# Layer-0 mixing moved to fp32 64x64 tiled matmuls on double-buffered x, with a new batch layout, unrolled PE and SP loops and a reordered VectorE step

A Trainium2 kernel in raw Bass, reviewed for correctness before it was run.

## The reference

~~~python
import numpy as np
import jax
import jax.numpy as jnp
def _softmax(x, axis=-1):
    return jax.nn.softmax(x, axis=axis)
def _gelu(x):
    return jax.nn.gelu(x, approximate=True)
def _silu(x):
    return jax.nn.silu(x)
def _sigmoid(x):
    return jax.nn.sigmoid(x)
def _layernorm(x, axis=-1, eps=1e-05):
    m = jnp.mean(x, axis=axis, keepdims=True)
    v = jnp.var(x, axis=axis, keepdims=True)
    return (x - m) / jnp.sqrt(v + eps)
def _scatter_add(tgt, idx, src, axis=0):
    return tgt.at[idx].add(src)
def _segment_sum(src, seg, n):
    return jax.ops.segment_sum(src, seg, n)
kernel_name = 'mk_adj_resnorm_d2_adj_r2_678535'
def setup_inputs(seed: int=0):
    np.random.seed(seed)
    _w = jnp.asarray
    def _rec_inputs():
        import jax
        import jax.numpy as jnp
        _gk = jax.random.key(seed)
        x = -9.229e-05 + 0.9999 * jax.random.normal(jax.random.fold_in(_gk, 1), (128, 64, 512), jnp.float32)
        _a = jax.random.bernoulli(jax.random.fold_in(_gk, 2), 0.0625, (64, 64))
        _a = jnp.logical_or(_a, jnp.swapaxes(_a, -1, -2))
        _a = jnp.logical_or(_a, jnp.eye(64, dtype=bool))
        _af = _a.astype(jnp.float32)
        adj = _af
        return (x, adj)
    x, adj = _rec_inputs()
    def _L0_gnn_setup():
        import jax, jax.numpy as jnp
        import numpy as np
        DIM = 199
        K_HOP = 3
        def _khop_support(n, k):
            A = np.eye(n, dtype=np.float64)
            idx = np.arange(n)
            A[idx, (idx + 1) % n] = 1.0
            A[(idx + 1) % n, idx] = 1.0
            S = np.linalg.matrix_power(A, k)
            return (S > 0).astype(np.float32)
        key = jax.random.key(seed)
        kx, kk = jax.random.split(key)
        batch, n, f = (128, DIM, 512)
        x = jax.random.normal(kx, (batch, n, f), dtype=jnp.float32)
        support = jnp.asarray(_khop_support(n, K_HOP))
        limit = float(np.sqrt(6.0 / (n + n)))
        kernel = jax.random.uniform(kk, (n, n), minval=-limit, maxval=limit, dtype=jnp.float32)
        bias = jnp.zeros((f,), dtype=jnp.float32)
        return {'x': x, 'support': support, 'kernel': kernel, 'bias': bias}
    _L0_gnn_all = _L0_gnn_setup()
    _L0_gnn_in = {k: v for k, v in _L0_gnn_all.items() if k in ('bias',)}
    del _L0_gnn_all
    def _L1_gnn_setup():
        import jax, jax.numpy as jnp
        import numpy as np
        EPS = 1e-08
        def _row_stochastic_causal(A, causal_mask):
            A = A * causal_mask
            deg = jnp.maximum(A.sum(axis=-1, keepdims=True), EPS)
            return A / deg
        key = jax.random.key(seed)
        k = jax.random.split(key, 5)
        B, N, D = (4, 1024, 512)
        s = 1.0 / np.sqrt(D)
        h = jax.random.normal(k[0], (B, N, D), dtype=jnp.float32)
        W_lang = jax.random.normal(k[1], (D, D), dtype=jnp.float32) * s
        W_grav = jax.random.normal(k[2], (D, D), dtype=jnp.float32) * s
        W_V = jax.random.normal(k[3], (D, D), dtype=jnp.float32) * s
        W_O = jax.random.normal(k[4], (D, D), dtype=jnp.float32) * s
        causal_mask = jnp.tril(jnp.ones((N, N), dtype=jnp.float32))
        gate_logit = jnp.zeros((), jnp.float32)
        log_sigma = jnp.zeros((), jnp.float32)
        return {'h': h, 'causal_mask': causal_mask, 'W_lang': W_lang, 'W_grav': W_grav, 'W_V': W_V, 'W_O': W_O, 'gate_logit': gate_logit, 'log_sigma': log_sigma}
    _L1_gnn_all = _L1_gnn_setup()
    _L1_gnn_in = {k: v for k, v in _L1_gnn_all.items() if k in ('W_lang', 'W_grav', 'W_V', 'W_O', 'gate_logit', 'log_sigma')}
    del _L1_gnn_all
    return {'x': x, 'adj': adj, 'L0_gnn_bias': _L0_gnn_in['bias'], 'L1_gnn_W_lang': _L1_gnn_in['W_lang'], 'L1_gnn_W_grav': _L1_gnn_in['W_grav'], 'L1_gnn_W_V': _L1_gnn_in['W_V'], 'L1_gnn_W_O': _L1_gnn_in['W_O'], 'L1_gnn_gate_logit': _L1_gnn_in['gate_logit'], 'L1_gnn_log_sigma': _L1_gnn_in['log_sigma']}
def reference(x, adj, L0_gnn_bias, L1_gnn_W_lang, L1_gnn_W_grav, L1_gnn_W_V, L1_gnn_W_O, L1_gnn_gate_logit, L1_gnn_log_sigma):
    import jax
    import jax.numpy as jnp
    def _L0_gnn_ref(x, support, kernel, bias):
        import jax, jax.numpy as jnp
        import numpy as np
        DIM = 199
        K_HOP = 3
        def _khop_support(n, k):
            A = np.eye(n, dtype=np.float64)
            idx = np.arange(n)
            A[idx, (idx + 1) % n] = 1.0
            A[(idx + 1) % n, idx] = 1.0
            S = np.linalg.matrix_power(A, k)
            return (S > 0).astype(np.float32)
        W = support * kernel
        out = jnp.einsum('bnf,nm->bmf', x, W)
        out = out + bias
        return out
    def _L1_gnn_ref(h, causal_mask, W_lang, W_grav, W_V, W_O, gate_logit, log_sigma):
        import jax, jax.numpy as jnp
        import numpy as np
        EPS = 1e-08
        def _row_stochastic_causal(A, causal_mask):
            A = A * causal_mask
            deg = jnp.maximum(A.sum(axis=-1, keepdims=True), EPS)
            return A / deg
        z_l = jnp.einsum('bnd,ed->bne', h, W_lang)
        z_g = jnp.einsum('bnd,ed->bne', h, W_grav)
        v = jnp.einsum('bnd,ed->bne', h, W_V)
        N = h.shape[-2]
        not_eye = 1.0 - jnp.eye(N, dtype=h.dtype)
        zn = z_l / jnp.maximum(jnp.linalg.norm(z_l, axis=-1, keepdims=True), EPS)
        A_l = jnp.maximum(jnp.einsum('bnd,bmd->bnm', zn, zn), 0.0) * not_eye
        sq = jnp.sum(z_g * z_g, axis=-1, keepdims=True)
        d2 = jnp.maximum(sq + jnp.swapaxes(sq, -1, -2) - 2.0 * jnp.einsum('bnd,bmd->bnm', z_g, z_g), 0.0)
        sigma = jnp.exp(log_sigma)
        A_g = jnp.exp(-d2 / (2.0 * sigma * sigma)) * not_eye
        K_l = _row_stochastic_causal(A_l, causal_mask)
        K_g = _row_stochastic_causal(A_g, causal_mask)
        w_l = jax.nn.sigmoid(gate_logit)
        K = w_l * K_l + (1.0 - w_l) * K_g
        out = jnp.einsum('bnm,bmd->bnd', K, v)
        return jnp.einsum('bnd,ed->bne', out, W_O)
    x = _layernorm(x + _L0_gnn_ref(x, adj, adj, L0_gnn_bias), axis=-1)
    x = _layernorm(x + _L1_gnn_ref(x, adj, L1_gnn_W_lang, L1_gnn_W_grav, L1_gnn_W_V, L1_gnn_W_O, L1_gnn_gate_logit, L1_gnn_log_sigma), axis=-1)
    return x
_drawn_inputs = setup_inputs
def setup_inputs(seed=0):
    import zlib
    import numpy as np
    out = dict(_drawn_inputs(seed))
    spreads = {'L0_gnn_bias': (0.0, 0.1)}
    factors = {}
    for name, (base, spread) in spreads.items():
        noise = np.random.default_rng([zlib.crc32(name.encode()), seed]).standard_normal(out[name].shape)
        drawn = base * np.exp(spread * noise) if base else spread * noise
        out[name] = jnp.asarray(drawn.astype(out[name].dtype))
    for name, factor in factors.items():
        out[name] = (out[name] * factor).astype(out[name].dtype)
    return out
~~~

## The kernel before

This version passed the check below.

Parts that the change does not touch are left out, as marked.

~~~python
import concourse.bass as bass
from concourse import mybir
from contextlib import ExitStack
def bass_two_layer_graph_resnorm(
    nc: bass.Bass,
    x: bass.AP,
    adj: bass.AP,
    bias: bass.AP,
    w_lang: bass.AP,
    w_grav: bass.AP,
    w_v: bass.AP,
    w_o: bass.AP,
    gate_logit: bass.AP,
    log_sigma: bass.AP,
    out: bass.AP,
):
    fp32 = mybir.dt.float32
    fp32r = mybir.dt.float32r
    ALU = mybir.AluOpType
    ACT = mybir.ActivationFunctionType
    B, N, D = x.shape
    R = 128
    NP = 4
    NG = B * N // (R * NP)
    DC = D // R
    GT = NP * R
    LN_EPS = 1e-5
    EPS = 1e-8
    L, G = 0, 1
    NBLK = DC * (DC + 1) // 2
    ROW_AT = [i * DC - i * (i - 1) // 2 for i in range(DC)]
    PROJ = [(L, 3), (L, 0), (L, 2), (L, 1), (G, 3), (G, 0), (G, 2), (G, 1)] + [("u", p) for p in range(NP)]
    NPROJ = len(PROJ)
    WARM_UP = 27
    NRING = 3
    NSETUP = 2 * DC + 2 * DC
    assert NG % 2 == 0 and NPROJ % NRING == 0
    def ring_of(k):
        return (NSETUP + k) % NRING
    x_v = x.rearrange("(g p b) n f -> g (b n) p f", p=NP, b=2)
    out_v = out.rearrange("(g p b) n f -> g (b n) p f", p=NP, b=2)
    ctx = ExitStack()
    with ctx:
        def sb(name, shape, dt=fp32):
            return ctx.enter_context(nc.sbuf_tensor(name, shape, dt))
        def pb(name):
            return ctx.enter_context(nc.psum_tensor(name, [R, 512], fp32))
        def sem(name):
            return ctx.enter_context(nc.semaphore(name))
        ident = sb("ident", [R, R])
        off_diag = sb("off_diag", [R, R])
        adj_bd = sb("adj_bd", [R, R])
        mask = sb("mask", [R, R])
        mix = sb("mix", [R, R])
        mix_hi = sb("mix_hi", [R, R], fp32r)
        mix_lo = sb("mix_lo", [R, R], fp32r)
        bias_bc = sb("bias_bc", [R, D])
        gates = sb("gates", [R, 2])
        gate_e = sb("gate_e", [R, 2])
        gate_t = sb("gate_t", [R, 4])
        inv_2s2 = sb("inv_2s2", [R, 1])
        mixw = sb("mixw", [R, 4])
        pow_neg_half = sb("pow_neg_half", [R, 2])
        T_hi = [sb(f"T_hi{s}", [R, NBLK, R], fp32r) for s in (L, G)]
        T_lo = [sb(f"T_lo{s}", [R, NBLK, R], fp32r) for s in (L, G)]
        M_hi = sb("M_hi", [R, DC, D], fp32r)
        M_lo = sb("M_lo", [R, DC, D], fp32r)
        x_sb = sb("x_sb", [R, NP, D])
        x_hi = sb("x_hi", [R, NP, D], fp32r)
        x_lo = sb("x_lo", [R, NP, D], fp32r)
        h_sb = [sb(f"h_sb{i}", [R, NP, D]) for i in range(2)]
        hT_hi = [sb(f"hT_hi{i}", [R, DC, GT], fp32r) for i in range(2)]
        hT_lo = [sb(f"hT_lo{i}", [R, DC, GT], fp32r) for i in range(2)]
        yT_hi = sb("yT_hi", [R, DC, 2, GT], fp32r)
        yT_lo = sb("yT_lo", [R, DC, 2, GT], fp32r)
        u_hi = sb("u_hi", [R, NP, D], fp32r)
        u_lo = sb("u_lo", [R, NP, D], fp32r)
        P_sb = [sb(f"P_sb{q}", [R, 2, 2, R]) for q in range(2)]
        diag_scr = sb("diag_scr", [R, 4, R])
# ... lines 80 to 108 left out
        z_nb = sb("z_nb", [R, NP])
        o_sb = sb("o_sb", [R, NP, D])
        w_raw = [sb("w_raw", [R, DC, D]), o_sb, h_sb[1]]
        yT_w = [t[:, :, :, :].rearrange("p a s t -> p (a s t)") for t in (yT_hi, yT_lo)]
        def half(view, k):
            return view[:, k * DC * D:(k + 1) * DC * D].rearrange("p (c d) -> p c d", c=DC)
        W_hi = [half(yT_w[0], 0), half(yT_w[0], 1), u_hi[:, :, :], hT_hi[1][:, :, :]]
        W_lo = [half(yT_w[1], 0), half(yT_w[1], 1), u_lo[:, :, :], hT_lo[1][:, :, :]]
        ring = [pb(f"ring{i}") for i in range(NRING)]
        bank_x = pb("bank_x")
        bank_k = pb("bank_k")
        bank_p = pb("bank_p")
        bank_pt = pb("bank_pt")
        bank_r = pb("bank_r")
        hT_banks = [bank_x, bank_k, bank_pt, bank_r]
        p_ps = bank_p[:, :].rearrange("r (p s c) -> r p s c", p=2, s=2)
        last_p_ps = bank_x[:, :].rearrange("r (p s c) -> r p s c", p=2, s=2)
        pt_ps = bank_pt[:, :].rearrange("r (p s c) -> r p s c", p=2, s=2)
        row_ps = bank_r[:, 0:2 * R].rearrange("r (p c) -> r p c", p=2)
        kt_ps = bank_pt[:, 0:2 * R].rearrange("r (p c) -> r p c", p=2)
        last_kt_ps = bank_p[:, 0:2 * R].rearrange("r (p c) -> r p c", p=2)
        w_loaded = [sem(f"w_loaded{i}") for i in range(4)]
        adj_zeroed = sem("adj_zeroed")
# ... lines 132 to 135 left out
        pow_ready = sem("pow_ready")
        mix_steps = sem("mix_steps")
        gate_exp = sem("gate_exp")
        gate_steps = sem("gate_steps")
        w_hi_done = sem("w_hi_done")
        w_lo_done = sem("w_lo_done")
        setup_done = sem("setup_done")
        setup_hi = sem("setup_hi")
        setup_split = sem("setup_split")
        x0_loaded = [sem(f"x0_loaded{c}") for c in range(2)]
        x_loaded = sem("x_loaded")
        x0_hi_done = sem("x0_hi_done")
        x_hi_done = sem("x_hi_done")
        x_lo_done = sem("x_lo_done")
        l0_done = sem("l0_done")
        y_added = sem("y_added")
        y_counted = sem("y_counted")
        y_stats = sem("y_stats")
        y_ve_done = sem("y_ve_done")
        y_rs_done = sem("y_rs_done")
        y_scale = sem("y_scale")
        h_ready = sem("h_ready")
        hT_done = sem("hT_done")
# ... lines 159 to 191 left out
        z_rs_done = sem("z_rs_done")
        z_scale = sem("z_scale")
        o_ready = sem("o_ready")
        o_last_ready = sem("o_last_ready")
        stored = [sem(f"stored{p}") for p in range(NP)]
        block = ctx.enter_context(nc.Block())
        def p_bank(g, q):
            return last_p_ps if isinstance(g, int) and g == NG - 1 and q else p_ps
        def out_rows(g):
            return x_sb if isinstance(g, int) and g == NG - 1 else o_sb
        def kt_bank(g):
            return last_kt_ps if isinstance(g, int) and g == NG - 1 else kt_ps
        def parts(hi, lo, hi2, lo2):
            return [(hi, hi2), (hi, lo2), (lo, hi2)]
        def settle(engine):
            engine.nop(nofuse=True)
        @block.sync
        def _(sp):
            sp.dma_start(x_sb[:, 0:2, :], x_v[0][:, 0:2, :]).then_inc(x0_loaded[0], 16)
            sp.wait_ge(adj_zeroed, 1)
            for b in range(2):
                s = slice(b * N, (b + 1) * N)
                sp.dma_start(adj_bd[s, s], adj).then_inc(adj_loaded, 16)
            sp.dma_start(w_raw[0][:, :, :], w_lang.rearrange("(c p) d -> p c d", p=R)).then_inc(w_loaded[0], 16)
            sp.dma_start(bias_bc[:, :], bias.partition_broadcast(R)).then_inc(bias_loaded, 16)
            sp.dma_start(x_sb[:, 2:4, :], x_v[0][:, 2:4, :]).then_inc(x0_loaded[1], 16)
            sp.dma_start(gates[:, 0:1], gate_logit.partition_broadcast(R)).then_inc(gates_loaded, 16)
            sp.dma_start(gates[:, 1:2], log_sigma.partition_broadcast(R)).then_inc(gates_loaded, 16)
            for i, w in ((1, w_grav), (2, w_v)):
                sp.dma_start(w_raw[i][:, :, :], w.rearrange("(c p) d -> p c d", p=R)).then_inc(w_loaded[i], 16)
            sp.wait_ge(w_lo_done, DC)
            sp.dma_start(w_raw[0][:, :, :], w_o.rearrange("(c p) d -> p c d", p=R)).then_inc(w_loaded[3], 16)
            sp.wait_ge(x_lo_done, NP)
            sp.dma_start(x_sb[:, :, :], x_v[1]).then_inc(x_loaded, 16)
            def load(g):
                sp.wait_ge(x_lo_done, NP * g)
                sp.dma_start(x_sb[:, :, :], x_v[g]).then_inc(x_loaded, 16)
            def store(g):
                for p in range(NP):
                    if isinstance(g, int) and g == NG - 1 and p == NP - 1:
                        sp.wait_ge(o_last_ready, 1)
                    else:
                        sp.wait_ge(o_ready, NP * g + p + 1)
                    sp.dma_start(out_v[g][:, p, :], out_rows(g)[:, p, :]).then_inc(stored[p], 16)
            load(2)
            with sp.Fori(1, NG - 2, 1) as g:
                load(g + 2)
                store(g - 1)
            store(NG - 3)
            store(NG - 2)
            store(NG - 1)
            for p in range(NP):
                sp.wait_ge(stored[p], 16 * NG)
        @block.tensor
        def _(pe):
            def layer0(g, q):
                duo = (2 * q, 2 * q + 1)
                pe.wait_ge(x_lo_done, NP * g + 2 * q + 2)
                if q:
                    pe.wait_ge(y_added, NP * g + 2)
                elif not (isinstance(g, int) and g < 2):
                    pe.wait_ge(p_copied, 2 * g - 2)
                for n, (w, r) in enumerate(parts(mix_hi, mix_lo, x_hi, x_lo)):
                    for p in duo:
                        last = pe.matmul((bank_x, bank_p)[p % 2][:, :], w[:, :], r[:, p, :], start=n == 0, stop=n == 2)
                        if n == 2:
                            last.then_inc(l0_done, 1)
            def transpose_h(g, par, p):
                pe.wait_ge(h_ready, NP * g + p + 1)
                if p == 0:
                    pe.wait_ge(y_added, NP * g + 3)
                elif isinstance(g, int) and g < 2:
                    pass
                elif p == 2:
                    pe.wait_ge(kt_split, 2 * g - 2)
                else:
                    pe.wait_ge(z_added, NP * g - NP)
                for c in range(DC):
                    s = slice(c * R, (c + 1) * R)
                    last = pe.transpose(hT_banks[p][:, s], h_sb[par][:, p, s], ident[:, :])
                last.then_inc(hT_done, 1)
            def project(g, par, k):
                kind, j = PROJ[k]
                if k == 0:
                    pe.wait_ge(hT_split, NP * g + NP)
                if isinstance(g, int) and g == 0 and k < NRING:
                    pe.wait_ge(setup_split, NSETUP - NRING + 1 + k)
                else:
                    pe.wait_ge(proj_split, NPROJ * g + k - NRING + 1)
                bank = ring[ring_of(k)]
                if kind == "u":
                    s = slice(j * R, (j + 1) * R)
                    terms = [(a[:, i, s], b[:, i, :]) for i in range(DC)
                             for a, b in parts(hT_hi[par], hT_lo[par], M_hi, M_lo)]
                else:
                    terms = [(a[:, ROW_AT[i] + j - i, :], b[:, i, :]) for i in range(j + 1)
                             for a, b in parts(T_hi[kind], T_lo[kind], hT_hi[par], hT_lo[par])]
                for n, (a, b) in enumerate(terms):
                    last = pe.matmul(bank[:, :], a, b, start=n == 0, stop=n == len(terms) - 1)
                last.then_inc(proj_done, 1)
            def gram(g, par, q):
                pe.wait_ge(proj_split, NPROJ * g + 2 * DC)
                if isinstance(g, int) and g == NG - 1:
                    if not q:
                        pe.wait_ge(p_copied, 2 * g)
                elif q:
                    pe.wait_ge(p_copied, 2 * g + q)
                else:
                    pe.wait_ge(y_added, NP * g + 2 * NP)
                for pp in range(2):
                    s = slice((2 * q + pp) * R, (2 * q + pp + 1) * R)
                    terms = [(a[:, i, s], b[:, i, :, s]) for i in range(DC)
                             for a, b in parts(hT_hi[par], hT_lo[par], yT_hi, yT_lo)]
                    for n, (a, b) in enumerate(terms):
                        last = pe.matmul(p_bank(g, q)[:, pp, :, :], a, b, start=n == 0, stop=n == len(terms) - 1)
                last.then_inc(gram_done, 1)
# ... lines 308 to 322 left out
            def transpose_k(g, q):
                pe.wait_ge(k_done, 2 * g + q + 1)
                if not (isinstance(g, int) and g == NG - 1):
                    pe.wait_ge(s2_done, 2 * g + 2)
                if q:
# ... lines 328 to 331 left out
            def apply_k(g, p):
                pe.wait_ge(kt_split, 2 * g + p // 2 + 1)
                pe.wait_ge(proj_split, NPROJ * g + 2 * DC + p + 1)
                if p == 1:
                    pe.wait_ge(x0_done, 2 * g + 2)
                elif p >= 2:
                    pe.wait_ge(z_added, NP * g + p - 1)
                bank = (bank_k, bank_r)[p % 2]
                for n, (a, b) in enumerate(parts(KT_hi[p // 2], KT_lo[p // 2], u_hi, u_lo)):
                    last = pe.matmul(bank[:, :], a[:, p % 2, :], b[:, p, :], start=n == 0, stop=n == 2)
                last.then_inc(ku_done, 1)
            def step(g, par, tail=True):
                project(g, par, 0)
                if tail:
# ... lines 346 to 360 left out
                if tail:
                    transpose_k(g - 1, 1)
                layer0(g + 1, 0)
                project(g, par, 8)
                if tail:
                    apply_k(g - 1, 2)
                    apply_k(g - 1, 3)
                layer0(g + 1, 1)
                project(g, par, 9)
                project(g, par, 10)
# ... lines 371 to 377 left out
            at = 0
            def setup(cols, terms, split_by=None, split_before=0):
                nonlocal at
                if at >= NRING:
                    pe.wait_ge(setup_split, at - NRING + 1)
                for n, (a, b) in enumerate(terms):
                    if split_by is not None and n % 3 == 0:
                        pe.wait_ge(split_by, split_before + n // 3 + 1)
                    last = pe.matmul(ring[at % NRING][:, 0:cols], a, b, start=n == 0, stop=n == len(terms) - 1)
                last.then_inc(setup_done, 1)
                at += 1
            pe.wait_ge(ident_ready, 2)
            for _ in range(WARM_UP):
                pe.transpose(bank_r[:, 0:R], ident[:, :], ident[:, :])
            pe.wait_ge(mix_steps, 5)
            for s in (L, G):
                layer0(0, s)
                for i in range(DC):
                    setup(D - i * R, [(a[:, e, i * R:(i + 1) * R], b[:, e, i * R:D]) for e in range(DC)
                                      for a, b in parts(W_hi[s], W_lo[s], W_hi[s], W_lo[s])],
                          w_lo_done if i == 0 else None, DC * s)
            pe.wait_ge(w_loaded[3], 16)
            for e in range(DC):
                if e == NRING:
# ... lines 402 to 408 left out
            for p in range(1, NP):
                transpose_h(0, 0, p)
            pe.wait_ge(w_lo_done, 3 * DC)
            for i in range(DC):
                setup(D, [(a[:, e, i * R:(i + 1) * R], b[:, e, :]) for e in range(DC)
                          for a, b in parts(W_hi[2], W_lo[2], W_hi[3], W_lo[3])],
                      setup_split if i == 0 else None, 2 * DC)
            step(0, 0, tail=False)
            step(1, 1)
            with pe.Fori(2, NG - 2, 2) as g:
                step(g, 0)
                step(g + 1, 1)
            step(NG - 2, 0)
            g = NG - 1
            project(g, 1, 0)
            transpose_p(g - 1, 0)
            project(g, 1, 1)
            project(g, 1, 2)
            project(g, 1, 3)
# ... lines 428 to 454 left out
        def proj_dst(k, which):
            kind, j = PROJ[k]
            if kind == "u":
                return (u_hi, u_lo)[which][:, j, :]
            return (yT_hi, yT_lo)[which][:, j, kind, :]
        @block.scalar
        def _(act):
            def copy(dst, src, scale=1.0):
                return act.activation(dst, src, ACT.Copy, scale=scale)
            def split_x(g, c):
                if c == 0:
                    act.wait_ge(x_loaded, 16 * g)
                    act.wait_ge(l0_done, NP * g)
                s = slice(2 * c, 2 * c + 2)
                copy(x_hi[:, s, :], x_sb[:, s, :]).then_inc(x_hi_done, 1)
            def split_x0(c):
                act.wait_ge(x0_loaded[c], 16)
                for p in (2 * c, 2 * c + 1):
                    copy(x_hi[:, p, :], x_sb[:, p, :]).then_inc(x0_hi_done, 1)
            def normalise_h(g, par, p):
                act.wait_ge(y_scale, 2 * g + p // 2 + 1)
                act.activation(h_sb[par][:, p, :], h_sb[par][:, p, :], ACT.Identity, scale=y_rs[:, p:p + 1],
                               bias=y_nb[:, p:p + 1]).then_inc(h_ready, 1)
            def hi_hT(g, par, p):
                act.wait_ge(hT_done, NP * g + p + 1)
                copy(hT_hi[par][:, :, p * R:(p + 1) * R],
                     hT_banks[p][:, :].rearrange("p (c r) -> p c r", c=DC)).then_inc(hT_hi_done, 1)
            def hi_proj(g, k):
                act.wait_ge(proj_done, NPROJ * g + k + 1)
                copy(proj_dst(k, 0), ring[ring_of(k)][:, :]).then_inc(proj_hi, 1)
            def copy_p(g, q):
                act.wait_ge(gram_done, 2 * g + q + 1)
                if not (isinstance(g, int) and g == 0):
                    act.wait_ge(s2_done, 2 * g + q - 1)
                copy(P_sb[q][:, :, :, :], p_bank(g, q)).then_inc(p_copied, 1)
            def exp_g(g, q):
                act.wait_ge(s2_done, 2 * g + q + 1)
                act.activation(E_g[:, :, :], S2[:, :, G, :], ACT.Exp, scale=inv_2s2[:, 0:1]).then_inc(exp_done, 1)
            def scale_l(g, q):
                act.wait_ge(coef_done, 2 * g + q + 1)
                for pp in range(2):
                    last = act.activation(K_l[:, pp, :], X_l[:, pp, :], ACT.Copy, scale=coef[:, pp:pp + 1])
                last.then_inc(kl_done, 1)
            def hi_kt(g, q):
                act.wait_ge(kt_done, 2 * g + q + 1)
                copy(KT_hi[q][:, :, :], kt_bank(g)).then_inc(kt_hi_done, 1)
            def normalise_out(g, p):
                act.wait_ge(z_scale, 2 * g + p // 2 + 1)
                act.activation(out_rows(g)[:, p, :], out_rows(g)[:, p, :], ACT.Identity, scale=z_rs[:, p:p + 1],
                               bias=z_nb[:, p:p + 1]).then_inc(o_ready, 1)
            def step(g, par, tail=True):
                split_x(g + 1, 0)
                split_x(g + 1, 1)
                hi_proj(g, 0)
                hi_proj(g, 1)
                if tail:
                    exp_g(g - 1, 0)
                hi_proj(g, 2)
                if tail:
                    scale_l(g - 1, 0)
                hi_proj(g, 3)
                if tail:
# ... lines 517 to 546 left out
            def hi_weight(i):
                act.wait_ge(w_loaded[i], 16)
                for c in range(DC):
                    copy(W_hi[i][:, c, :], w_raw[i][:, c, :]).then_inc(w_hi_done, 1)
            def hi_row(s, i):
                at = DC * s + i
                act.wait_ge(setup_done, at + 1)
                bank = ring[at % NRING]
                last = copy(T_hi[s][:, ROW_AT[i], :], bank[:, 0:R])
                if i < DC - 1:
                    last = copy(T_hi[s][:, ROW_AT[i] + 1:ROW_AT[i] + DC - i, :],
                                bank[:, R:D - i * R].rearrange("p (b c) -> p b c", c=R), scale=2.0)
                last.then_inc(setup_hi, 1)
            split_x0(0)
            hi_weight(0)
            split_x0(1)
            act.wait_ge(gates_loaded, 32)
            act.activation(gate_e[:, 0:1], gates[:, 0:1], ACT.Exp, scale=-1.0)
            act.activation(gate_e[:, 1:2], gates[:, 1:2], ACT.Exp).then_inc(gate_exp, 1)
            hi_row(L, 0)
            hi_weight(1)
            for i in range(1, DC):
                hi_row(L, i)
            normalise_h(0, 0, 0)
            normalise_h(0, 0, 1)
# ... lines 572 to 576 left out
            def hi_value(dst, at):
                for i in range(DC):
                    act.wait_ge(setup_done, at + i + 1)
                    copy(dst[:, i, :], ring[(at + i) % NRING][:, :]).then_inc(setup_hi, 1)
            hi_value(W_hi[3], 2 * DC)
            for p in range(NP):
# ... lines 583 to 585 left out
            step(1, 1)
            with act.Fori(2, NG - 2, 2) as g:
                step(g, 0)
                step(g + 1, 1)
            step(NG - 2, 0)
            g = NG - 1
            hi_proj(g, 0)
            hi_proj(g, 1)
# ... lines 594 to 624 left out
        def _(dve):
            def add_y(g, par, q):
                for p in (2 * q, 2 * q + 1):
                    dve.wait_ge(l0_done, NP * g + p + 1)
                    dve.tensor_tensor(h_sb[par][:, p, :], (bank_x, bank_p)[p % 2][:, :], bias_bc[:, :],
                                      ALU.add).then_inc(y_added, 1)
            def count_y(g, par, q):
                duo = (2 * q, 2 * q + 1)
                for p in duo:
                    dve.wait_ge(y_added, NP * g + p + 1)
# ... lines 635 to 640 left out
            def lo_hT(g, par, p):
                dve.wait_ge(hT_hi_done, NP * g + p + 1)
                s = slice(p * R, (p + 1) * R)
                dve.tensor_tensor(hT_lo[par][:, :, s], hT_banks[p][:, :].rearrange("p (c r) -> p c r", c=DC),
                                  hT_hi[par][:, :, s], ALU.subtract).then_inc(hT_split, 1)
            def lo_proj(g, k):
                dve.wait_ge(proj_hi, NPROJ * g + k + 1)
                dve.tensor_tensor(proj_dst(k, 1), ring[ring_of(k)][:, :], proj_dst(k, 0),
                                  ALU.subtract).then_inc(proj_split, 1)
            def diagonals(g, q):
                dve.wait_ge(p_copied, 2 * g + q + 1)
                if q:
# ... lines 653 to 706 left out
            def lo_kt(g, q):
                dve.wait_ge(kt_hi_done, 2 * g + q + 1)
                dve.tensor_tensor(KT_lo[q][:, :, :], kt_bank(g), KT_hi[q][:, :, :], ALU.subtract).then_inc(kt_split, 1)
            def add_z_pair(g, par, p):
                dve.wait_ge(ku_done, NP * g + p + 1)
                if not (isinstance(g, int) and g in (0, NG - 1)):
                    dve.wait_ge(stored[p], 16 * g)
                dve.tensor_tensor(out_rows(g)[:, p, :], (bank_k, bank_r)[p % 2][:, :], h_sb[par][:, p, :],
                                  ALU.add).then_inc(z_added, 1)
            def count_z_pair(g, p):
                dve.wait_ge(z_added, NP * g + p + 1)
                dve.bn_stats(z_bn[:, p, :], out_rows(g)[:, p, :]).then_inc(z_counted, 1)
            def gather_z(g, q):
                dve.wait_ge(z_counted, NP * g + 2 * q + 2)
                if isinstance(g, int) and g == NG - 1:
                    dve.wait_ge(z_scale, 2 * g - 1 + q)
                settle(dve)
# ... lines 724 to 733 left out
            def step(g, par, tail=True):
                if tail:
                    diagonals(g - 1, 1)
                lo_proj(g, 0)
                if tail:
# ... lines 739 to 762 left out
                count_y(g + 1, 1 - par, 0)
                lo_proj(g, 8)
                if tail:
                    add_z(g - 1, 1 - par, 1)
                    count_z(g - 1, 1)
                add_y(g + 1, 1 - par, 1)
                count_y(g + 1, 1 - par, 1)
                lo_proj(g, 9)
                lo_proj(g, 10)
                diagonals(g, 0)
                lo_hT(g + 1, 1 - par, 0)
                lo_hT(g + 1, 1 - par, 1)
                lo_proj(g, 11)
                lo_hT(g + 1, 1 - par, 2)
                lo_hT(g + 1, 1 - par, 3)
            dve.wait_ge(ident_ready, 2)
            dve.tensor_scalar(off_diag[:, :], ident[:, :], -1.0, 1.0, ALU.mult, ALU.add).then_inc(mix_steps, 1)
            dve.wait_ge(adj_loaded, 32)
            dve.tensor_tensor(mix[:, :], adj_bd[:, :], adj_bd[:, :], ALU.mult).then_inc(mix_steps, 1)
            dve.wait_ge(mix_steps, 2)
            dve.tensor_tensor(mix[:, :], mix[:, :], ident[:, :], ALU.add).then_inc(mix_steps, 1)
            dve.wait_ge(mix_steps, 3)
            dve.tensor_copy(mix_hi[:, :], mix[:, :]).then_inc(mix_steps, 1)
            dve.wait_ge(mix_steps, 4)
            dve.tensor_tensor(mix_lo[:, :], mix[:, :], mix_hi[:, :], ALU.subtract).then_inc(mix_steps, 1)
            def lo_weight(i, first, end):
                for c in range(first, end):
                    dve.wait_ge(w_hi_done, DC * i + c + 1)
                    dve.tensor_tensor(W_lo[i][:, c, :], w_raw[i][:, c, :], W_hi[i][:, c, :],
                                      ALU.subtract).then_inc(w_lo_done, 1)
            def lo_row(s, i):
                at = DC * s + i
                dve.wait_ge(setup_hi, at + 1)
                bank = ring[at % NRING]
                first = ROW_AT[i]
                last = dve.tensor_tensor(T_lo[s][:, first, :], bank[:, 0:R], T_hi[s][:, first, :], ALU.subtract)
                if i < DC - 1:
                    b = slice(first + 1, first + DC - i)
                    last = dve.scalar_tensor_tensor(
                        T_lo[s][:, b, :], bank[:, R:D - i * R].rearrange("p (b c) -> p b c", c=R), 2.0,
                        T_hi[s][:, b, :], ALU.mult, ALU.subtract)
                last.then_inc(setup_split, 1)
            def split_x0(c):
                for p in (2 * c, 2 * c + 1):
                    dve.wait_ge(x0_hi_done, p + 1)
                    dve.tensor_tensor(x_lo[:, p, :], x_sb[:, p, :], x_hi[:, p, :], ALU.subtract).then_inc(x_lo_done, 1)
            split_x0(0)
            dve.tensor_tensor(mask[:, :], adj_bd[:, :], off_diag[:, :], ALU.mult).then_inc(mix_steps, 1)
            lo_weight(0, 0, DC)
            split_x0(1)
            dve.wait_ge(bias_loaded, 16)
            add_y(0, 0, 0)
            lo_row(L, 0)
            count_y(0, 0, 0)
            lo_weight(1, 0, 2)
            lo_row(L, 1)
            lo_weight(1, 2, DC)
            lo_row(L, 2)
            lo_row(L, 3)
# ... lines 822 to 838 left out
            def lo_value(hi, lo, at):
                for i in range(DC):
                    dve.wait_ge(setup_hi, at + i + 1)
                    dve.tensor_tensor(lo[:, i, :], ring[(at + i) % NRING][:, :], hi[:, i, :],
                                      ALU.subtract).then_inc(setup_split, 1)
            lo_value(W_hi[3], W_lo[3], 2 * DC)
            for p in range(NP):
# ... lines 846 to 848 left out
            step(1, 1)
            with dve.Fori(2, NG - 2, 2) as g:
                step(g, 0)
                step(g + 1, 1)
            step(NG - 2, 0)
            g = NG - 1
            diagonals(g - 1, 1)
            lo_proj(g, 0)
            similarities(g - 1, 0)
# ... lines 858 to 873 left out
            count_z(g - 1, 0)
            diagonals(g, 0)
            count_z_pair(g - 1, 2)
            add_p(g, 0)
            diagonals(g, 1)
            weigh(g, 0)
            coefficients(g, 0)
# ... lines 881 to 900 left out
            count_z_pair(g, 3)
            gather_z(g, 1)
            dve.wait_ge(z_scale, 2 * g + 2)
            settle(dve)
            last_rows = out_rows(g)[:, NP - 1, :]
            dve.tensor_scalar(last_rows, last_rows, z_rs[:, NP - 1:NP], z_nb[:, NP - 1:NP], ALU.mult,
                              ALU.add).then_inc(o_last_ready, 1)
        @block.gpsimd
        def _(pool):
            def split_x(g, p):
                pool.wait_ge(x_hi_done, 2 * g + p // 2 - 1)
                pool.tensor_tensor(x_lo[:, p, :], x_sb[:, p, :], x_hi[:, p, :], ALU.subtract).then_inc(x_lo_done, 1)
            def scale_of(stats, ve_done, rs_done, scale, mv, ve, nm, rs, nb, d, q):
                pq = slice(2 * q, 2 * q + 2)
                pool.wait_ge(stats, d + 1)
                settle(pool)
                pool.tensor_scalar(ve[:, pq], mv[:, pq, 1], LN_EPS, None, ALU.add).then_inc(ve_done, 1)
                pool.wait_ge(ve_done, d + 1)
                pool.tensor_tensor(rs[:, pq], ve[:, pq], pow_neg_half[:, :], ALU.pow).then_inc(rs_done, 1)
                pool.tensor_scalar(nm[:, pq], mv[:, pq, 0], -1.0, None, ALU.mult).then_inc(rs_done, 1)
                pool.wait_ge(rs_done, 2 * d + 2)
                pool.tensor_tensor(nb[:, pq], nm[:, pq], rs[:, pq], ALU.mult).then_inc(scale, 1)
            def scale_y(g, q):
                scale_of(y_stats, y_ve_done, y_rs_done, y_scale, y_mv, y_ve, y_nm, y_rs, y_nb, 2 * g + q, q)
            def scale_z(g, q):
                scale_of(z_stats, z_ve_done, z_rs_done, z_scale, z_mv, z_ve, z_nm, z_rs, z_nb, 2 * g + q, q)
            def columns(g, q):
                d = 2 * g + q
                pool.wait_ge(sq_done, d + 1)
                settle(pool)
                pool.tensor_scalar(sq_floor[q][:, :], sq[q][:, L, :], EPS * EPS, None, ALU.max).then_inc(floor_done, 1)
                pool.wait_ge(floor_done, d + 1)
                pool.tensor_tensor(inv_norm[q][:, :], sq_floor[q][:, :], pow_neg_half[:, :],
                                   ALU.pow).then_inc(cols_ready, 1)
                pool.tensor_scalar(sq_eps[q][:, :], sq_floor[q][:, :], 2 * EPS, None, ALU.mult).then_inc(sq_eps_done, 1)
                pool.wait_ge(cols_ready, d + 1)
                pool.wait_ge(sq_eps_done, d + 1)
                pool.tensor_tensor(floors[q][:, 0:2], sq_eps[q][:, :], inv_norm[q][:, :],
                                   ALU.mult).then_inc(floors_ready, 1)
            def step(g, tail=True):
                if tail:
                    columns(g - 1, 1)
                for p in range(NP):
                    split_x(g + 1, p)
                for q in range(2):
                    if tail:
                        scale_z(g - 1, q)
                    scale_y(g + 1, q)
                columns(g, 0)
            pool.memset(adj_bd[:, :], 0.0).then_inc(adj_zeroed, 1)
            pool.memset(ident[:, :], 0.0).then_inc(ident_ready, 1)
            pool.wait_ge(ident_ready, 1)
            pool.affine_select(out=ident[:, :], in_=ident[:, :], compare_op=ALU.not_equal, fill=1.0, base=0,
                               pattern=[[-1, R]], channel_multiplier=1).then_inc(ident_ready, 1)
            pool.memset(pow_neg_half[:, :], -0.5)
            pool.memset(floors[0][:, 2:4], EPS)
            pool.memset(floors[1][:, 2:4], EPS).then_inc(pow_ready, 1)
            pool.wait_ge(pow_ready, 1)
            for q in range(2):
                scale_y(0, q)
            step(0, tail=False)
            step(1)
            with pool.Fori(2, NG - 2, 1) as g:
                step(g)
            step(NG - 2)
            g = NG - 1
            columns(g - 1, 1)
            scale_z(g - 1, 0)
# ... lines 969 to 971 left out
            for q in range(2):
                pool.wait_ge(o_ready, NP * (g - 1) + 2 * q + 2)
                scale_z(g, q)
_INS = ['x', 'adj', 'L0_gnn_bias', 'L1_gnn_W_lang', 'L1_gnn_W_grav', 'L1_gnn_W_V', 'L1_gnn_W_O', 'L1_gnn_gate_logit',
        'L1_gnn_log_sigma']
_OUTS = [((128, 64, 512), 'float32')]
def kernel(**inputs):
    import numpy as _np
    import concourse.bacc as _bacc
    from concourse import mybir as _mybir
    from concourse.bass_utils import run_bass_kernel_spmd as _run
    nc = _bacc.Bacc("TRN2", target_bir_lowering=False, num_devices=1)
    arrays, args = {}, []
    for name in _INS:
        a = _np.ascontiguousarray(inputs[name])
        arrays[f"in_{name}_dram"] = a
        args.append(nc.dram_tensor(f"in_{name}_dram", a.shape, _mybir.dt.from_np(a.dtype), kind="ExternalInput").ap())
    for i, (shape, dtype) in enumerate(_OUTS):
        dt = _mybir.dt.from_np(_np.dtype(dtype))
        args.append(nc.dram_tensor(f"out_{i}_dram", shape, dt, kind="ExternalOutput").ap())
    bass_two_layer_graph_resnorm(nc, *args)
    r = _run(nc, [arrays], core_ids=[0])
    got = tuple(r.results[0][f"out_{i}_dram"] for i in range(len(_OUTS)))
    return got[0]
~~~

## The change

The change drops the hi/lo split of `x` and `mix`. Layer 0 becomes four plain fp32 matmuls per half group, each 64x64 on its own tile of the array, so ScalarE and GpSimd no longer prepare `x_hi` and `x_lo`. `x_sb` becomes a pair of buffers chosen by `g % 2`, loaded directly by SP and released by `l0_done`. The batch order inside a group changes so that each row tile owns one PSUM bank, and the store view is changed to match. VectorE runs `diagonals(g, 0)` after the `lo_hT` calls so that the next projections can start earlier.

~~~diff
--- before.py
+++ after.py
@@ -36,10 +36,10 @@
     NSETUP = 2 * DC + 2 * DC
     assert NG % 2 == 0 and NPROJ % NRING == 0
     def ring_of(k):
         return (NSETUP + k) % NRING
-    x_v = x.rearrange("(g p b) n f -> g (b n) p f", p=NP, b=2)
-    out_v = out.rearrange("(g p b) n f -> g (b n) p f", p=NP, b=2)
+    x_v = x.rearrange("(g a t) n f -> g a n t f", a=2, t=NP)
+    out_v = out.rearrange("(g a h c) n f -> g a h (c n) f", a=2, h=2, c=2)
     ctx = ExitStack()
     with ctx:
         def sb(name, shape, dt=fp32):
             return ctx.enter_context(nc.sbuf_tensor(name, shape, dt))
@@ -51,10 +51,8 @@
         off_diag = sb("off_diag", [R, R])
         adj_bd = sb("adj_bd", [R, R])
         mask = sb("mask", [R, R])
         mix = sb("mix", [R, R])
-        mix_hi = sb("mix_hi", [R, R], fp32r)
-        mix_lo = sb("mix_lo", [R, R], fp32r)
         bias_bc = sb("bias_bc", [R, D])
         gates = sb("gates", [R, 2])
         gate_e = sb("gate_e", [R, 2])
         gate_t = sb("gate_t", [R, 4])
@@ -64,11 +62,9 @@
         T_hi = [sb(f"T_hi{s}", [R, NBLK, R], fp32r) for s in (L, G)]
         T_lo = [sb(f"T_lo{s}", [R, NBLK, R], fp32r) for s in (L, G)]
         M_hi = sb("M_hi", [R, DC, D], fp32r)
         M_lo = sb("M_lo", [R, DC, D], fp32r)
-        x_sb = sb("x_sb", [R, NP, D])
-        x_hi = sb("x_hi", [R, NP, D], fp32r)
-        x_lo = sb("x_lo", [R, NP, D], fp32r)
+        x_sb = [sb(f"x_sb{i}", [R, NP, D]) for i in range(2)]
         h_sb = [sb(f"h_sb{i}", [R, NP, D]) for i in range(2)]
         hT_hi = [sb(f"hT_hi{i}", [R, DC, GT], fp32r) for i in range(2)]
         hT_lo = [sb(f"hT_lo{i}", [R, DC, GT], fp32r) for i in range(2)]
         yT_hi = sb("yT_hi", [R, DC, 2, GT], fp32r)
@@ -142,12 +138,9 @@
         setup_done = sem("setup_done")
         setup_hi = sem("setup_hi")
         setup_split = sem("setup_split")
         x0_loaded = [sem(f"x0_loaded{c}") for c in range(2)]
-        x_loaded = sem("x_loaded")
-        x0_hi_done = sem("x0_hi_done")
-        x_hi_done = sem("x_hi_done")
-        x_lo_done = sem("x_lo_done")
+        x_loaded = [sem(f"x_loaded{i}") for i in range(2)]
         l0_done = sem("l0_done")
         y_added = sem("y_added")
         y_counted = sem("y_counted")
         y_stats = sem("y_stats")
@@ -197,45 +190,47 @@
         block = ctx.enter_context(nc.Block())
         def p_bank(g, q):
             return last_p_ps if isinstance(g, int) and g == NG - 1 and q else p_ps
         def out_rows(g):
-            return x_sb if isinstance(g, int) and g == NG - 1 else o_sb
+            return x_sb[0] if isinstance(g, int) and g == NG - 1 else o_sb
         def kt_bank(g):
             return last_kt_ps if isinstance(g, int) and g == NG - 1 else kt_ps
         def parts(hi, lo, hi2, lo2):
             return [(hi, hi2), (hi, lo2), (lo, hi2)]
         def settle(engine):
             engine.nop(nofuse=True)
         @block.sync
         def _(sp):
-            sp.dma_start(x_sb[:, 0:2, :], x_v[0][:, 0:2, :]).then_inc(x0_loaded[0], 16)
+            def load_x(g, done, t=slice(0, NP)):
+                for a in range(2):
+                    sp.dma_start(x_sb[g % 2][a * N:(a + 1) * N, t, :], x_v[g][a][:, t, :]).then_inc(done, 16)
+            load_x(0, x0_loaded[0], slice(0, 2))
             sp.wait_ge(adj_zeroed, 1)
             for b in range(2):
                 s = slice(b * N, (b + 1) * N)
                 sp.dma_start(adj_bd[s, s], adj).then_inc(adj_loaded, 16)
             sp.dma_start(w_raw[0][:, :, :], w_lang.rearrange("(c p) d -> p c d", p=R)).then_inc(w_loaded[0], 16)
             sp.dma_start(bias_bc[:, :], bias.partition_broadcast(R)).then_inc(bias_loaded, 16)
-            sp.dma_start(x_sb[:, 2:4, :], x_v[0][:, 2:4, :]).then_inc(x0_loaded[1], 16)
+            load_x(0, x0_loaded[1], slice(2, 4))
             sp.dma_start(gates[:, 0:1], gate_logit.partition_broadcast(R)).then_inc(gates_loaded, 16)
             sp.dma_start(gates[:, 1:2], log_sigma.partition_broadcast(R)).then_inc(gates_loaded, 16)
             for i, w in ((1, w_grav), (2, w_v)):
                 sp.dma_start(w_raw[i][:, :, :], w.rearrange("(c p) d -> p c d", p=R)).then_inc(w_loaded[i], 16)
             sp.wait_ge(w_lo_done, DC)
             sp.dma_start(w_raw[0][:, :, :], w_o.rearrange("(c p) d -> p c d", p=R)).then_inc(w_loaded[3], 16)
-            sp.wait_ge(x_lo_done, NP)
-            sp.dma_start(x_sb[:, :, :], x_v[1]).then_inc(x_loaded, 16)
+            load_x(1, x_loaded[1])
             def load(g):
-                sp.wait_ge(x_lo_done, NP * g)
-                sp.dma_start(x_sb[:, :, :], x_v[g]).then_inc(x_loaded, 16)
+                sp.wait_ge(l0_done, NP * g - NP)
+                load_x(g, x_loaded[g % 2])
             def store(g):
                 for p in range(NP):
                     if isinstance(g, int) and g == NG - 1 and p == NP - 1:
                         sp.wait_ge(o_last_ready, 1)
                     else:
                         sp.wait_ge(o_ready, NP * g + p + 1)
-                    sp.dma_start(out_v[g][:, p, :], out_rows(g)[:, p, :]).then_inc(stored[p], 16)
+                    sp.dma_start(out_v[g][p % 2][p // 2], out_rows(g)[:, p, :]).then_inc(stored[p], 16)
             load(2)
-            with sp.Fori(1, NG - 2, 1) as g:
+            for g in range(1, NG - 2):
                 load(g + 2)
                 store(g - 1)
             store(NG - 3)
             store(NG - 2)
@@ -243,20 +238,23 @@
             for p in range(NP):
                 sp.wait_ge(stored[p], 16 * NG)
         @block.tensor
         def _(pe):
-            def layer0(g, q):
-                duo = (2 * q, 2 * q + 1)
-                pe.wait_ge(x_lo_done, NP * g + 2 * q + 2)
-                if q:
+            def layer0(g, h):
+                if g == 0:
+                    pe.wait_ge(x0_loaded[h], 32)
+                else:
+                    pe.wait_ge(x_loaded[g % 2], 32 * ((g + 1) // 2))
+                if h:
                     pe.wait_ge(y_added, NP * g + 2)
-                elif not (isinstance(g, int) and g < 2):
+                elif g >= 2:
                     pe.wait_ge(p_copied, 2 * g - 2)
-                for n, (w, r) in enumerate(parts(mix_hi, mix_lo, x_hi, x_lo)):
-                    for p in duo:
-                        last = pe.matmul((bank_x, bank_p)[p % 2][:, :], w[:, :], r[:, p, :], start=n == 0, stop=n == 2)
-                        if n == 2:
-                            last.then_inc(l0_done, 1)
+                for c in range(2):
+                    for a in range(2):
+                        rows, cols = slice(a * N, (a + 1) * N), slice(c * N, (c + 1) * N)
+                        last = pe.matmul((bank_x, bank_p)[a][cols, :], mix[rows, rows], x_sb[g % 2][rows, 2 * h + c, :],
+                                         start=True, stop=True, tile_position=(a * N, c * N))
+                last.then_inc(l0_done, 2)
             def transpose_h(g, par, p):
                 pe.wait_ge(h_ready, NP * g + p + 1)
                 if p == 0:
                     pe.wait_ge(y_added, NP * g + 3)
@@ -388,9 +386,9 @@
                 at += 1
             pe.wait_ge(ident_ready, 2)
             for _ in range(WARM_UP):
                 pe.transpose(bank_r[:, 0:R], ident[:, :], ident[:, :])
-            pe.wait_ge(mix_steps, 5)
+            pe.wait_ge(mix_steps, 3)
             for s in (L, G):
                 layer0(0, s)
                 for i in range(DC):
                     setup(D - i * R, [(a[:, e, i * R:(i + 1) * R], b[:, e, i * R:D]) for e in range(DC)
@@ -414,9 +412,9 @@
                           for a, b in parts(W_hi[2], W_lo[2], W_hi[3], W_lo[3])],
                       setup_split if i == 0 else None, 2 * DC)
             step(0, 0, tail=False)
             step(1, 1)
-            with pe.Fori(2, NG - 2, 2) as g:
+            for g in range(2, NG - 2, 2):
                 step(g, 0)
                 step(g + 1, 1)
             step(NG - 2, 0)
             g = NG - 1
@@ -460,18 +458,8 @@
         @block.scalar
         def _(act):
             def copy(dst, src, scale=1.0):
                 return act.activation(dst, src, ACT.Copy, scale=scale)
-            def split_x(g, c):
-                if c == 0:
-                    act.wait_ge(x_loaded, 16 * g)
-                    act.wait_ge(l0_done, NP * g)
-                s = slice(2 * c, 2 * c + 2)
-                copy(x_hi[:, s, :], x_sb[:, s, :]).then_inc(x_hi_done, 1)
-            def split_x0(c):
-                act.wait_ge(x0_loaded[c], 16)
-                for p in (2 * c, 2 * c + 1):
-                    copy(x_hi[:, p, :], x_sb[:, p, :]).then_inc(x0_hi_done, 1)
             def normalise_h(g, par, p):
                 act.wait_ge(y_scale, 2 * g + p // 2 + 1)
                 act.activation(h_sb[par][:, p, :], h_sb[par][:, p, :], ACT.Identity, scale=y_rs[:, p:p + 1],
                                bias=y_nb[:, p:p + 1]).then_inc(h_ready, 1)
@@ -502,10 +490,8 @@
                 act.wait_ge(z_scale, 2 * g + p // 2 + 1)
                 act.activation(out_rows(g)[:, p, :], out_rows(g)[:, p, :], ACT.Identity, scale=z_rs[:, p:p + 1],
                                bias=z_nb[:, p:p + 1]).then_inc(o_ready, 1)
             def step(g, par, tail=True):
-                split_x(g + 1, 0)
-                split_x(g + 1, 1)
                 hi_proj(g, 0)
                 hi_proj(g, 1)
                 if tail:
                     exp_g(g - 1, 0)
@@ -556,11 +542,9 @@
                 if i < DC - 1:
                     last = copy(T_hi[s][:, ROW_AT[i] + 1:ROW_AT[i] + DC - i, :],
                                 bank[:, R:D - i * R].rearrange("p (b c) -> p b c", c=R), scale=2.0)
                 last.then_inc(setup_hi, 1)
-            split_x0(0)
             hi_weight(0)
-            split_x0(1)
             act.wait_ge(gates_loaded, 32)
             act.activation(gate_e[:, 0:1], gates[:, 0:1], ACT.Exp, scale=-1.0)
             act.activation(gate_e[:, 1:2], gates[:, 1:2], ACT.Exp).then_inc(gate_exp, 1)
             hi_row(L, 0)
@@ -768,24 +752,20 @@
                 add_y(g + 1, 1 - par, 1)
                 count_y(g + 1, 1 - par, 1)
                 lo_proj(g, 9)
                 lo_proj(g, 10)
-                diagonals(g, 0)
                 lo_hT(g + 1, 1 - par, 0)
                 lo_hT(g + 1, 1 - par, 1)
                 lo_proj(g, 11)
                 lo_hT(g + 1, 1 - par, 2)
                 lo_hT(g + 1, 1 - par, 3)
+                diagonals(g, 0)
             dve.wait_ge(ident_ready, 2)
             dve.tensor_scalar(off_diag[:, :], ident[:, :], -1.0, 1.0, ALU.mult, ALU.add).then_inc(mix_steps, 1)
             dve.wait_ge(adj_loaded, 32)
             dve.tensor_tensor(mix[:, :], adj_bd[:, :], adj_bd[:, :], ALU.mult).then_inc(mix_steps, 1)
             dve.wait_ge(mix_steps, 2)
             dve.tensor_tensor(mix[:, :], mix[:, :], ident[:, :], ALU.add).then_inc(mix_steps, 1)
-            dve.wait_ge(mix_steps, 3)
-            dve.tensor_copy(mix_hi[:, :], mix[:, :]).then_inc(mix_steps, 1)
-            dve.wait_ge(mix_steps, 4)
-            dve.tensor_tensor(mix_lo[:, :], mix[:, :], mix_hi[:, :], ALU.subtract).then_inc(mix_steps, 1)
             def lo_weight(i, first, end):
                 for c in range(first, end):
                     dve.wait_ge(w_hi_done, DC * i + c + 1)
                     dve.tensor_tensor(W_lo[i][:, c, :], w_raw[i][:, c, :], W_hi[i][:, c, :],
@@ -801,16 +781,10 @@
                     last = dve.scalar_tensor_tensor(
                         T_lo[s][:, b, :], bank[:, R:D - i * R].rearrange("p (b c) -> p b c", c=R), 2.0,
                         T_hi[s][:, b, :], ALU.mult, ALU.subtract)
                 last.then_inc(setup_split, 1)
-            def split_x0(c):
-                for p in (2 * c, 2 * c + 1):
-                    dve.wait_ge(x0_hi_done, p + 1)
-                    dve.tensor_tensor(x_lo[:, p, :], x_sb[:, p, :], x_hi[:, p, :], ALU.subtract).then_inc(x_lo_done, 1)
-            split_x0(0)
             dve.tensor_tensor(mask[:, :], adj_bd[:, :], off_diag[:, :], ALU.mult).then_inc(mix_steps, 1)
             lo_weight(0, 0, DC)
-            split_x0(1)
             dve.wait_ge(bias_loaded, 16)
             add_y(0, 0, 0)
             lo_row(L, 0)
             count_y(0, 0, 0)
@@ -906,11 +880,8 @@
             dve.tensor_scalar(last_rows, last_rows, z_rs[:, NP - 1:NP], z_nb[:, NP - 1:NP], ALU.mult,
                               ALU.add).then_inc(o_last_ready, 1)
         @block.gpsimd
         def _(pool):
-            def split_x(g, p):
-                pool.wait_ge(x_hi_done, 2 * g + p // 2 - 1)
-                pool.tensor_tensor(x_lo[:, p, :], x_sb[:, p, :], x_hi[:, p, :], ALU.subtract).then_inc(x_lo_done, 1)
             def scale_of(stats, ve_done, rs_done, scale, mv, ve, nm, rs, nb, d, q):
                 pq = slice(2 * q, 2 * q + 2)
                 pool.wait_ge(stats, d + 1)
                 settle(pool)
@@ -939,10 +910,8 @@
                                    ALU.mult).then_inc(floors_ready, 1)
             def step(g, tail=True):
                 if tail:
                     columns(g - 1, 1)
-                for p in range(NP):
-                    split_x(g + 1, p)
                 for q in range(2):
                     if tail:
                         scale_z(g - 1, q)
                     scale_y(g + 1, q)
~~~

## The check

The check is the build for the chip, then a run in the instruction-level simulator with its race detector on. The run must end, and the outputs must be finite and agree with the reference within bounds. The ways it can end:

A. it passes
B. a data race: two accesses to the same memory (SBUF, PSUM or DRAM) that nothing orders, a PSUM bank conflict among them
C. a semaphore race: a wait that different increments can meet, or an increment or clear that is not ordered with a wait and can change what the wait sees
D. deadlock or hang: instructions wait on each other for ever, whether the build finds the cycle, the simulator stops, or the run times out
E. NaN or inf turns up in an output or on the way
F. wrong values: finite, but they differ from the reference by more than the check allows
G. a read of memory that was never written or still holds another tile's data, or an access out of bounds
H. the build refuses the kernel: no space, an operand or instruction that the hardware rules do not allow, or a check of the builder such as low-precision accumulation
I. the chip stops the program with an error

## The review, before the run

Constants: NG=16, NP=4, N=64, DC=4.

**Layout.** Row half `a`, slot `t=2h+c` holds batch 8g+4a+2h+c. The matmul writes bank `a`, partitions `c*N..`. `add_y` reads `(bank_x, bank_p)[p % 2]` with p=2h+a. The store uses `out_v[g][p % 2][p // 2]`, which is a=p%2, h=p//2 and rows (c n), so it names the same batch. `mix[rows, rows]` is adj²+I, indexed [n, m], as the einsum needs.

**PE tiles.** `tile_position=(a * N, c * N)` agrees with the start partitions of the operands and the output. Row tile 0 writes only `bank_x` and row tile 1 only `bank_p`. Two row tiles therefore never meet in one bank and quadrant. Each matmul has `start=True`, and its zero region is its own two quadrants, so c=1 does not disturb c=0. N=512 fp32 is one bank. Full fp32 replaces a three-term split, so accuracy should not fall.

**`l0_done`.** Each call adds 2 and each group adds 4. `add_y` waits for 4g+1 to 4g+4, and each wait is met by the right half. The increment sits on the last of four in-order matmuls. An increment of 2 on a compute instruction is unusual. That matmul carries no wait of its own.

**`x_sb` reuse.** `load(g)` waits `NP * g - NP`, which is layer0(g-2) complete, the last reader of that buffer. `load_x(1, ...)` fills a fresh buffer.

**`x_loaded`.** Two DMAs of 16 make 32 per load. PE waits `32 * ((g + 1) // 2)`: g=2 gives 32, g=14 gives 224 (7 loads), g=15 gives 256 (8 loads). A later load on the same semaphore is issued only after PE has passed the earlier wait, so increments cannot mix. `x0_loaded[h]` reaches 32.

**Last group.** `out_rows(15)` is `x_sb[0]`, while group 15 reads `x_sb[1]`. The DVE write follows `ku_done` of group 15, which PE reaches after layer0(14).

**Lost ordering from `split_x`.** GpSimd used to wait on `x_hi_done`, which kept it behind ScalarE.
- `z_rs`/`z_nb`: `z_stats(g-1)` follows `add_z_pair(g-1)`, which waits `stored[p]`. That follows `o_ready` of g-2, so `normalise_out(g-2)` has read them. The tail has its own `o_ready` wait.
- `y_rs`/`y_nb`: `y_stats(g+1)` follows layer0(g+1), then `hT_split` of g through `project(g, par, 0)`, then `h_ready` of g. This is closed.
- `columns`: `sq_done` follows `gram(g, q)` at the end of the PE step, after the earlier readers.

**Moved `diagonals(g, 0)`.** `lo_hT(g+1)` needs transposes that wait on `h_ready`, `y_added`, `kt_split` and `z_added`; none needs `diagonals(g, 0)`. GpSimd runs `scale_y(g+1)` before `columns(g, 0)`, so no cycle appears. `P_sb[0]` is rewritten only after `s2_done`. `diagonals(g, 1)` now follows directly and reuses `diag_scr`; its hidden body starts with an `if q:` branch, most likely the guard for this.

**`mix_steps`.** off_diag=1, product=2, sum=3, mask=4. PE waits 3. The mask read of `off_diag` is covered by the wait for 2. A hidden wait for the old count of 6 would hang, but none is shown, and later DVE self-waits such as `y_added` already order the mask.

**Loops.** SP loads 3..15 and stores 0..12, then 13..15. PE runs even g from 2 to 12 and then step 14. The trips are unchanged, and integer-only tests such as `g >= 2` now always see integers. `load(g+2)` before `store(g-1)` blocks only on layer0(g), which needs no later store.

**Space.** Two split buffers and two mix copies go and one x buffer comes, so SBUF use falls. Three semaphores also go and one comes.

Least trust: the fp32 matmul with `tile_position` and `then_inc(l0_done, 2)`, because they depend on what the builder accepts; after that, the hidden `diagonals` body.

A 76%, B 6%, C 3%, D 4%, E 1%, F 3%, G 1%, H 5%, I 1%.

Forecast: A

## The result

The version passed the check. It also gave the right result on a Trainium2 chip.

## An earlier try

An earlier version of this change failed with a semaphore race:

~~~text
SemaphoreRace: PE (I-563) waits for semaphore $120 x_loaded >= 32, which can be met by SP (I-67) (incremented it to 16), SP (I-68) (incremented it to 32) and also by SP (I-70) (incremented it to 48), SP (I-71) (incremented it to 64): on hardware the wait may pass after either.
~~~

From that version to this one:

~~~diff
--- before.py
+++ after.py
@@ -133,19 +133,19 @@
         mix_steps = sem("mix_steps")
         gate_exp = sem("gate_exp")
         gate_steps = sem("gate_steps")
         w_hi_done = sem("w_hi_done")
         w_lo_done = sem("w_lo_done")
         setup_done = sem("setup_done")
         setup_hi = sem("setup_hi")
         setup_split = sem("setup_split")
         x0_loaded = [sem(f"x0_loaded{c}") for c in range(2)]
-        x_loaded = sem("x_loaded")
+        x_loaded = [sem(f"x_loaded{i}") for i in range(2)]
         l0_done = sem("l0_done")
         y_added = sem("y_added")
         y_counted = sem("y_counted")
         y_stats = sem("y_stats")
         y_ve_done = sem("y_ve_done")
         y_rs_done = sem("y_rs_done")
         y_scale = sem("y_scale")
         h_ready = sem("h_ready")
         hT_done = sem("hT_done")
@@ -211,22 +211,22 @@
             sp.dma_start(w_raw[0][:, :, :], w_lang.rearrange("(c p) d -> p c d", p=R)).then_inc(w_loaded[0], 16)
             sp.dma_start(bias_bc[:, :], bias.partition_broadcast(R)).then_inc(bias_loaded, 16)
             load_x(0, x0_loaded[1], slice(2, 4))
             sp.dma_start(gates[:, 0:1], gate_logit.partition_broadcast(R)).then_inc(gates_loaded, 16)
             sp.dma_start(gates[:, 1:2], log_sigma.partition_broadcast(R)).then_inc(gates_loaded, 16)
             for i, w in ((1, w_grav), (2, w_v)):
                 sp.dma_start(w_raw[i][:, :, :], w.rearrange("(c p) d -> p c d", p=R)).then_inc(w_loaded[i], 16)
             sp.wait_ge(w_lo_done, DC)
             sp.dma_start(w_raw[0][:, :, :], w_o.rearrange("(c p) d -> p c d", p=R)).then_inc(w_loaded[3], 16)
-            load_x(1, x_loaded)
+            load_x(1, x_loaded[1])
             def load(g):
                 sp.wait_ge(l0_done, NP * g - NP)
-                load_x(g, x_loaded)
+                load_x(g, x_loaded[g % 2])
             def store(g):
                 for p in range(NP):
                     if isinstance(g, int) and g == NG - 1 and p == NP - 1:
                         sp.wait_ge(o_last_ready, 1)
                     else:
                         sp.wait_ge(o_ready, NP * g + p + 1)
                     sp.dma_start(out_v[g][p % 2][p // 2], out_rows(g)[:, p, :]).then_inc(stored[p], 16)
             load(2)
             for g in range(1, NG - 2):
@@ -237,19 +237,19 @@
             store(NG - 1)
             for p in range(NP):
                 sp.wait_ge(stored[p], 16 * NG)
         @block.tensor
         def _(pe):
             def layer0(g, h):
                 if g == 0:
                     pe.wait_ge(x0_loaded[h], 32)
                 else:
-                    pe.wait_ge(x_loaded, 32 * g)
+                    pe.wait_ge(x_loaded[g % 2], 32 * ((g + 1) // 2))
                 if h:
                     pe.wait_ge(y_added, NP * g + 2)
                 elif g >= 2:
                     pe.wait_ge(p_copied, 2 * g - 2)
                 for c in range(2):
                     for a in range(2):
                         rows, cols = slice(a * N, (a + 1) * N), slice(c * N, (c + 1) * N)
                         last = pe.matmul((bank_x, bank_p)[a][cols, :], mix[rows, rows], x_sb[g % 2][rows, 2 * h + c, :],
                                          start=True, stop=True, tile_position=(a * N, c * N))
~~~

## Why

**`x_loaded`, the place a run decides.** In the earlier try both buffers shared one semaphore, and PE waited `pe.wait_ge(x_loaded, 32 * g)`. Load 1 is issued without waiting for any layer-0 work of group 1. `load(2)` waits only for `l0_done` to reach 4, which is layer 0 of group 0. So loads 1 and 2 can be in flight together.

The four increments in the message, to 16, 32, 48 and 64, are the first on that semaphore: two DMAs of load 1, then two of load 2. The wait for 32 is the one with g=1, and any mixture of the four could meet it. PE could then read `x_sb[1]` before load 1 had landed. The Trainium skill's page "DMA: Bandwidth & Descriptors" warns of the same thing and advises one semaphore per slot in flight.

The shown version has one semaphore per buffer, `load_x(g, x_loaded[g % 2])`. Load g+2 is the next on the same semaphore, and it waits for `l0_done` of 4g+4, so layer0(g) has finished and its wait is already past. The counts fit: `32 * ((g + 1) // 2)` gives 32 for g=1 and g=2, 224 for g=14 and 256 for g=15. The two DMAs of one load may share the semaphore, because PE waits for their full sum.

**Reuse of `x_sb`.** With the splits gone, only layer 0 reads the loaded rows, so `sp.wait_ge(l0_done, NP * g - NP)` is a complete release. One group less in that count would let load g overwrite rows that layer0(g-2) still reads (not run).

**`l0_done`.** Each call adds 2 on its last matmul, so group g moves the count from 4g to 4g+2 and then 4g+4. `add_y` waits for 4g+1 to 4g+4, and each value is met by the right half. One increment covers four matmuls, because the skill's page "TensorE: Matmul & The Clock Gate" says matmuls complete in program order. An increment of 1 would leave the later waits unmet (not run).

**PSUM.** `(bank_x, bank_p)[a][cols, :]` gives each row tile its own bank, and the two `c` values take different partition halves. Indexing the bank by `c` would have put both row tiles on the same partitions of one bank (not run). Half 1 reuses both banks only after `y_added` reaches 4g+2. For g of 2 and more, half 0 waits for `p_copied` of 2g-2, so both grams of group g-2 have left `bank_p`.

**Layout.** Input `"(g a t) n f -> g a n t f"` with t=2h+c, bank a and partitions (c n) name batch 8g+4a+2h+c. `out_v[g][p % 2][p // 2]` with p=2h+a names the same batch. Keeping the old `out_v` with its old store index would have permuted batches and given finite wrong values (not run). The residual comes from the identity in `mix`.

**Unrolled loops.** `x_sb[g % 2]` indexes a Python list, so SP and PE now use `range`, with the old trip counts. ScalarE, VectorE and GpSimd keep `Fori` and index no buffer by the parity of a symbolic `g`.

**Not settled singly.** The pass covers the moved `diagonals(g, 0)`, the orderings that `split_x` used to give GpSimd, and the fp32 tiles only as a whole. Parts of `diagonals` and of the PE step are left out above, so their guards cannot be quoted.

## On a chip

The chip run gave the right result, so the fp32 64x64 tiles and the new layout worked there in that run. A simulator pass alone is no proof for the chip. The skill's page "PSUM — Partial Sum Buffer" says two row tiles writing one bank and quadrant at the same time are not arbitrated: they raise an error, or at one or two fp32 columns give silently wrong sums. For the layer-0 tiles the bank index `a` in the code rules that out.

## The review in hindsight

The forecast was right. The step that separates this version from the earlier try was "A later load on the same semaphore is issued only after PE has passed the earlier wait, so increments cannot mix", backed by the counts 32, 224 and 256. That is exactly the property the earlier try lacked.

The layout, `l0_done` and bank arguments also agree with the code. The two doubts it ranked highest, `tile_position` on fp32 and an increment of 2 on a matmul, were doubts about what the builder accepts, and the run answered them.

One real weakness is the `columns` point. "after the earlier readers" names neither the readers nor the line that orders them, so that suspicion was closed by assertion while the `z_rs` and `y_rs` points were traced wait by wait. The guard in `diagonals` was a guess, but it was marked as one, and its body is left out above.

## What to carry to other kernels

When one buffer becomes two so that loads can run ahead, split the load semaphore as well. For each wait, list every DMA on that semaphore that may be in flight together with the ones it counts, and require that only those whose full sum is awaited can be among them. When a stage that touched a buffer is removed, recount who still reads the buffer and check that the release waits cover every remaining reader. When the batch order of an input view changes, follow one index through tile, bank and slot to the output view.
